# A change to a kernel

A Trainium2 kernel in raw Bass. Each change is traced through the code before it is run; then its result is given, and at the end why.

## The inputs

The reference program's inputs, by name, type and shape:

~~~text
x: float32 [4, 512, 256]
ctx_1024: float32 [4, 512, 256]
L0_xattn_wq: float32 [256, 256]
L0_xattn_bq: float32 [256]
L0_xattn_wk: float32 [256, 256]
L0_xattn_bk: float32 [256]
L0_xattn_wv: float32 [256, 256]
L0_xattn_bv: float32 [256]
L0_xattn_wo: float32 [256, 256]
L0_xattn_bo: float32 [256]
L0_ffn_routing_token: float32 [256]
L0_ffn_light_gamma: float32 [256]
L0_ffn_light_w1: float32 [256, 128]
L0_ffn_light_b1: float32 [128]
L0_ffn_light_w2: float32 [128, 256]
L0_ffn_light_b2: float32 [256]
L0_ffn_heavy_gamma: float32 [256]
L0_ffn_heavy_w1: float32 [256, 1024]
L0_ffn_heavy_b1: float32 [1024]
L0_ffn_heavy_w2: float32 [1024, 256]
L0_ffn_heavy_b2: float32 [256]
L1_xattn_W_reduce: float32 [256, 256]
L1_xattn_b_reduce: float32 [256]
L1_ffn_Wr: float32 [256, 8]
L1_ffn_router_bias: float32 [8]
L1_ffn_Wg: float32 [4, 256, 128]
L1_ffn_Wu: float32 [4, 256, 128]
L1_ffn_Wd: float32 [4, 128, 256]
L1_ffn_conv_w: float32 [4, 1, 256]
L1_ffn_conv_b: float32 [256]
L2_xattn_Wq: float32 [256, 256]
L2_xattn_Wk: float32 [256, 256]
L2_xattn_Wv: float32 [256, 256]
L2_xattn_Wp: float32 [256, 256]
L2_xattn_focusing_factor: float32 []
L2_ffn_router_w: float32 [256, 8]
L2_ffn_gate_w: float32 [8, 256, 256]
L2_ffn_up_w: float32 [8, 256, 256]
L2_ffn_down_w: float32 [8, 256, 256]
L2_ffn_shared_gate_w: float32 [256, 512]
L2_ffn_shared_up_w: float32 [256, 512]
L2_ffn_shared_down_w: float32 [512, 256]
L3_xattn_Wk1: float32 [256, 256]
L3_xattn_Wq1: float32 [256, 256]
L3_xattn_Wv1: float32 [256, 256]
L3_xattn_Wk2: float32 [256, 256]
L3_xattn_Wq2: float32 [256, 256]
L3_xattn_Wv2: float32 [256, 256]
L3_xattn_W1: float32 [256, 256]
L3_xattn_b1: float32 [256]
L3_xattn_W2: float32 [256, 256]
L3_xattn_b2: float32 [256]
L3_xattn_gamma: float32 [256]
L3_xattn_beta: float32 [256]
L3_ffn_w_gate: int32 [768, 256]
L3_ffn_w_up: int32 [768, 256]
L3_ffn_w_down: int32 [256, 768]
~~~

## The kernel

This version passes the check below. Parts that the changes do not touch are left out, as marked.

~~~python
from contextlib import ExitStack
from itertools import cycle
import concourse.bass as bass
from concourse import mybir
# ... lines 5 to 10 stand in the diff
P = 128
NB, S, D = 4, 512, 256
NT = S // P
# ... lines 14 to 16 left out
BIG = 3.0e38
# ... lines 18 to 29 left out
WGLOBAL = (None, None, 0, 256)
# ... lines 31 to 42 stand in the diff
    at, out = 0, {}
# ... lines 44 to 79 left out
FIRST = [
# ... lines 81 to 85 left out
    + [("rank", 5), ("kv", 4), ("rankx", 3), ("n2", 2), ("n2a", 2), ("xt2", 1.5), ("s1", 5), ("p1", 3), ("o1", 4),
       ("n3", 2), ("n3a", 2), ("xt3", 1.5), ("r3", 5), ("g0", 3.4), ("ct", 4), ("g1", 3.4), ("d0", 2), ("g2", 3.4),
       ("d1", 2), ("g3", 3.4), ("d2", 2), ("d3", 2)],
]
# ... lines 90 to 98 stand in the diff
    + [(f"m{m}", 3.4) for m in range(6)] + [("y70", 5), ("y71", 5)],
]
def merged(a, c):
    out = []
    for half, chunks in enumerate((a, c)):
        total, at = sum(w for _, w in chunks), 0
# ... lines 105 to 110 left out
def interleaved(first, second):
    for stage in range(NB + 1):
        run = [first(stage) if stage < NB else iter(()), second(stage - 1) if stage else iter(())]
        coming = [next(r, None) for r in run]
        for half, name in order_of(stage):
            if coming[half] == name:
# ... lines 117 to 123 stand in the diff
            return stack.enter_context(nc.sbuf_tensor(name, shape, dt))
        def sem(name):
            return stack.enter_context(nc.semaphore(name))
# ... lines 127 to 131 left out
        ring2 = sb("ring2", [P, NSLOT2, WIDE2])
# ... lines 133 to 138 left out
        def W2(b, i, at, n, k):
            return ring2[:, (len(PIECES2) * b + i) % NSLOT2, at:at + n].rearrange("p (k n) -> p k n", k=k)
# ... lines 141 to 146 left out
        def K(name):
            at, n = koff[name]
            return const[:, at:at + n]
        def KB(name):
            at, n = boff[name]
            return constb[:, at:at + n]
        x_ = sb("x", [P, 2, NT, D])
        xn = [sb(f"xn{i}", [P, NT, D]) for i in range(2)]
        xnT_ = [sb(f"xnT{i}", [P, 2, 4 + S]) for i in range(2)]
# ... lines 156 to 162 stand in the diff
        one = sb("one", [P, ONE])
        two_ = sb("two", [P, TWO])
        at_small = [0]
        def sm(n, shape=None):
            a = small[:, at_small[0]:at_small[0] + n]
            at_small[0] += n
            assert at_small[0] <= SMALL
            return a if shape is None else a.rearrange("p (a b) -> p a b", a=shape)
# ... lines 171 to 173 left out
            def take(self, n):
                a = self.t[:, self.at:self.at + n]
                self.at += n
                assert self.at <= self.size, self.at
                return a
        def v3(ap, a):
            return ap.rearrange("p (a b) -> p a b", a=a)
# ... lines 181 to 208 left out
        tb = [sm(64, NT) for _ in range(2)]
        t8 = [sm(32, NT) for _ in range(2)]
        tr = [sm(64, NT) for _ in range(2)]
        cw = [sm(40, NT) for _ in range(2)]
        c46 = [sm(NT) for _ in range(2)]
        fsum = [sm(NT) for _ in range(2)]
        psumm = [sm(NT) for _ in range(2)]
        fmax = [sm(NT) for _ in range(2)]
# ... lines 217 to 222 stand in the diff
        V0 = ar.take(NT * NH * 32).rearrange("p (t h n) -> p t h n", t=NT, h=NH)
# ... lines 224 to 234 left out
        ar = Area(one, ONE)
# ... lines 236 to 252 left out
        ar = Area(one, ONE)
# ... lines 254 to 256 left out
        ar = Area(one, ONE)
        sg3 = v3(ar.take(2 * S), 2)
        hid3 = v3(ar.take(2 * S), 2)
        taps = v3(ar.take(4 * P), 4)
# ... lines 261 to 266 stand in the diff
        y4 = v3(ar.take(NT * D), NT)
        yT4 = v3(ar.take(2 * S), 2)
        ym = fb
# ... lines 270 to 275 stand in the diff
        K6[0] = v3(ar.take(2 * S), 2)
        att = v3(ar.take(NT * D), NT)
        n1 = v3(ar.take(NT * D), NT)
        V6[0] = v3(ar.take(NT * D), NT)
        K6[1] = v3(ar.take(2 * S), 2)
        V6[1] = v3(ar.take(NT * D), NT)
        Q6 = v3(ar.take(2 * S), 2)
# ... lines 283 to 285 left out
        attT = K6[0]
        h6 = Q6
# ... lines 288 to 292 left out
        chunk2_loaded = [sem(f"chunk2_loaded{i}") for i in range(NSLOT2)]
        const_loaded = sem("const_loaded")
        constb_loaded = [sem(f"constb_loaded{i}") for i in range(2)]
        setup_done = sem("setup_done")
        setup_step = sem("setup_step")
# ... lines 298 to 337 left out
        sparse_ready = [sem(f"sparse_ready{i}") for i in range(2)]
# ... lines 339 to 344 stand in the diff
        globals_ready = sem("globals_ready")
# ... lines 346 to 352 left out
        def got(eng, key):
            eng.wait_ge(psum_filled[PLACE[key][0]], PLACE[key][1] + 1)
            return psb(key)
        def in_sbuf(eng, key):
            eng.wait_ge(psum_taken[PLACE[key][0]], PLACE[key][1] + 1)
# ... lines 358 to 360 left out
        def wait_piece2(eng, b, i):
            n = len(PIECES2) * b + i
            eng.wait_ge(chunk2_loaded[n % NSLOT2], 16 * (n // NSLOT2 + 1))
        def tok(t):
            return slice(t * P, (t + 1) * P)
        block = stack.enter_context(nc.Block())
        @block.tensor
        def _(pe):
            T = nc.tensor
            ident = K("ident")
            identb = KB("identb")
            def room(key, at):
                assert key not in PLACE, key
                PLACE[key] = (at, placed[at])
                if placed[at]:
                    pe.wait_ge(psum_taken[at], placed[at])
                placed[at] += 1
                return psb(key)
            def full(ins, key):
                ins.then_inc(psum_filled[bank(key)], 1)
            def mm(out_, lhs, rhs, ks, start=True, stop=True):
                ks = list(ks)
                for k in ks:
                    ins = T.matmul(out_, lhs(k), rhs(k), start=start and k == ks[0], stop=stop and k == ks[-1])
                return ins
# ... lines 386 to 410 left out
            def token_major(key, at, i, act_T, w, bias=None, idle=0):
                o = room(key, at)
                keep_clock(o, idle)
                for t in (2 * i, 2 * i + 1):
                    ot = o[:, (t % 2) * D:(t % 2 + 1) * D]
                    if bias is not None:
                        vector(ot, bias)
                    ins = mm(ot, lambda k: act_T[:, k, tok(t)], lambda k: w[:, k, :], range(2), start=bias is None)
                full(ins, key)
            def chan_major(key, at, w, c, act_T, idle=0):
                o = room(key, at)
                keep_clock(o, idle)
                full(mm(o, lambda k: w[:, k, c:c + P], lambda k: act_T[:, k, :], range(2)), key)
# ... lines 424 to 534 left out
            def first(b):
                alone = b == 0
                banks, hold = (cycle(range(7)), 7) if alone else (cycle(range(4)), 4)
                ctxT = ctxT_[:, b % 2, :, :]
# ... lines 539 to 690 left out
                def expert(e, at, n, k):
# ... lines 692 to 696 left out
                def down(e):
                    in_sbuf(pe, (b, "U3", e))
                    for i in range(2):
                        key = (b, "Y3", e, i)
                        o = room(key, next(banks))
                        for t in (2 * i, 2 * i + 1):
                            ins = T.matmul(o[:, (t % 2) * D:(t % 2 + 1) * D], hid3[:, e % 2, tok(t)],
                                           expert(e, 512, 256, 1)[:, 0, :], start=True, stop=True)
                        full(ins, key)
# ... lines 706 to 727 left out
            def second(b):
                alone = b == NB - 1
                banks = cycle(range(8)) if alone else cycle((5, 6, 7))
                ctxT = ctxT_[:, b % 2, :, :]
# ... lines 732 to 764 left out
                def down(e, i):
                    for f in range(2):
                        in_sbuf(pe, (b, "U5", e, f))
# ... lines 768 to 807 stand in the diff
                        yield "ab"[a] + str(t)
# ... lines 809 to 839 left out
                    if a == 0:
# ... lines 841 to 843 left out
                        transposed(b, "aT6", lambda t, h: att[:, t, h * P:(h + 1) * P], banks)
# ... lines 845 to 863 stand in the diff
                    yield f"m{m}"
                    if m == 0:
# ... lines 866 to 873 stand in the diff
                        for m in range(6):
                            in_sbuf(pe, (b, "U7", m))
                    key = (b, "Y7", i)
# ... lines 877 to 883 stand in the diff
        def _(sp):
            def load_ctxT(b):
                sp.dma_start(ctxT_[:, b % 2, :, :].rearrange("p t d -> p (t d)"),
                             ctxT_in[b * P:(b + 1) * P, :]).then_inc(ctxT_loaded[b % 2], 16)
            def load_ctxs(b):
                sp.dma_start(ctxs[:, :, :].rearrange("p t d -> p (t d)"), ctxs_in[b * P:(b + 1) * P, :]).then_inc(ctxs_loaded, 16)
            def load_x(b):
                sp.dma_start(x_[:, b % 2, :, :].rearrange("p t d -> p (t d)"), x_in[b * P:(b + 1) * P, :]).then_inc(x_loaded[b % 2], 16)
            def load_xn(b):
                sp.dma_start(xn[0][:, :, :].rearrange("p t d -> p (t d)"), x_in[b * P:(b + 1) * P, :]).then_inc(xn_loaded, 16)
            def load_piece1(n):
                i = n % len(PIECES1)
                if n < NB * len(PIECES1):
                    sp.dma_start(ring1[:, n % NSLOT1, 0:PIECES1[i]],
                                 first_in[i * P:(i + 1) * P, 0:PIECES1[i]]).then_inc(chunk1_loaded[n % NSLOT1], 16)
            def load_piece2(n):
                i = n % len(PIECES2)
# ... lines 901 to 910 stand in the diff
            sp.dma_start(const[:, :], const_in).then_inc(const_loaded, 16)
            load_xn(0)
            sp.dma_start(rows[:, :], rows_in).then_inc(const_loaded, 16)
            load_piece1(1)
            sp.dma_start(staged[:, 0:FIRSTB], constb_in[:, 0:FIRSTB]).then_inc(constb_loaded[0], 16)
            sp.dma_start(staged[:, FIRSTB:bn], constb_in[:, FIRSTB:bn]).then_inc(constb_loaded[1], 16)
            load_x(0)
            load_piece1(2)
# ... lines 919 to 926 stand in the diff
                if b >= 2:
                    sp.wait_ge(out_stored, 32 * (b - 1))
# ... lines 929 to 952 left out
                yield "d3"
# ... lines 954 to 987 stand in the diff
            interleaved(first, second)
            sp.wait_ge(out_stored, NB * 32)
        @block.gpsimd
        def _(pool):
            g = nc.gpsimd
            g.memset(eps6, 1e-6).then_inc(setup_step, 1)
            g.memset(mhalf, -0.5).then_inc(setup_step, 1)
            g.memset(onesk[:, :], 1.0 / K_EFF).then_inc(setup_step, 1)
            for i in range(2):
# ... lines 997 to 1003 stand in the diff
                n_step[0] += 1
                ins.then_inc(pool_step, 1)
                pool.wait_ge(pool_step, n_step[0])
            def rstd_of(b, half, n, eps):
                pool.wait_ge(ln_stats[half], NORMS[half] * b + n + 1)
                link(g.tensor_scalar(var[half], mv[half][:, :, 1], eps, None, ALU.add))
                g.tensor_tensor(rstd[half], var[half], mhalf, ALU.pow).then_inc(ln_rstd[half], 1)
                pool.wait_ge(ln_rstd[half], NORMS[half] * b + n + 1)
            def first(b):
                x = x_[:, b % 2, :, :]
                def add_row(name):
                    g.tensor_tensor(x, x, row(name, NT), ALU.add).then_inc(x_biased, 1)
# ... lines 1016 to 1068 left out
                g.tensor_scalar(rmsr, rmsr, 16.0, None, ALU.mult).then_inc(rms_ready, 1)
# ... lines 1070 to 1073 left out
                for i in range(4):
                    g.tensor_scalar(taps[:, i, :], K("ident"), col("convw", i), None, ALU.mult).then_inc(taps_ready, 1)
# ... lines 1076 to 1084 left out
            def second(b):
                yield "n4"
                rstd_of(b, 1, 0, 1e-5)
                yield "xt4"
# ... lines 1089 to 1095 stand in the diff
        @block.scalar
# ... lines 1097 to 1103 stand in the diff
                o = got(act, key)
                taken(A(dst, o if src is None else src(o), ACT.Copy), key)
            n_step = [0]
            def link(ins):
                n_step[0] += 1
                ins.then_inc(act_step, 1)
                act.wait_ge(act_step, n_step[0])
            def focus_abs(b, w, i):
                for j in range(2):
                    o = got(act, (b, w, j))
                    A(fa[i][:, 2 * j:2 * j + 2, :].rearrange("p t d -> p (t d)"), o, ACT.Abs, scale=0.01).then_inc(abs_ready[i], 1)
            def focus_log(b, w, i):
                in_sbuf(act, (b, w, 0))
                in_sbuf(act, (b, w, 1))
                A(fa[i], fb[i], ACT.Ln, bias=eps6).then_inc(log_ready[i], 1)
# ... lines 1119 to 1123 left out
            def first(b):
# ... lines 1125 to 1138 left out
                if b == 0:
                    yield "q0"
                    act.wait_ge(constb_loaded[0], 16)
                    A(constb[:, 0:FIRSTB], staged[:, 0:FIRSTB], ACT.Copy).then_inc(setup_done, 1)
# ... lines 1143 to 1216 left out
                A(score, kcol, ACT.Exp).then_inc(score_ready, 1)
# ... lines 1218 to 1230 left out
                for t in range(NT):
                    A(extra[:, t, :], xn[0][:, t, :], ACT.Relu, scale=cw[0][:, t, 7:8]).then_inc(extra_ready, 1)
# ... lines 1233 to 1238 left out
            def second(b):
# ... lines 1240 to 1254 left out
                copy((b, "xT5", 0), xnT[1][:, 0, :])
# ... lines 1256 to 1268 stand in the diff
                    taken(A(Q6[:, h, :], o, ACT.Copy, scale=scale), (b, "Q6", a, h))
# ... lines 1270 to 1304 left out
                for m in range(2):
                    o = got(act, (b, "h6", m))
# ... lines 1307 to 1314 stand in the diff
                for m in range(6):
# ... lines 1316 to 1320 left out
            interleaved(first, second)
        @block.vector
# ... lines 1323 to 1329 stand in the diff
            def link(ins):
                n_step[0] += 1
                ins.then_inc(dve_step, 1)
                dve.wait_ge(dve_step, n_step[0])
# ... lines 1334 to 1337 left out
            def copy(key, dst):
                taken(V.tensor_copy(dst, got(dve, key)), key)
            def norm_stats(half, src):
                for t in range(NT):
                    n_step[0] += 1
                    V.bn_stats(stats[half][:, t, :], src[:, t, :]).then_inc(dve_step, 1)
                for t in range(NT):
                    dve.wait_ge(dve_step, n_step[0] - NT + 1 + t)
                    ins = V.bn_aggr(mv[half][:, t, :], stats[half][:, t, :])
                ins.then_inc(ln_stats[half], 1)
            def normalised(b, half, n, src, dst):
# ... lines 1349 to 1351 left out
                for t in range(NT):
                    V.tensor_scalar(dst[:, t, :], src[:, t, :], mv[half][:, t, 0:1], rstd[half][:, t:t + 1],
                                    ALU.subtract, ALU.mult).then_inc(xn_ready[half], 1)
            def centred(b, n, src, dst):
                dve.wait_ge(ln_stats[1], NORMS[1] * b + n + 1)
                for t in range(NT):
                    n_step[0] += 1
                    V.scalar_tensor_tensor(dst[:, t, :], src[:, t, :], mv[1][:, t, 0:1], row("gamma"),
                                           ALU.subtract, ALU.mult).then_inc(dve_step, 1)
                return n_step[0]
            def scaled(b, n, dst, done):
                idx = NORMS[1] * b + n
                dve.wait_ge(ln_rstd[1], idx + 1)
                for t in range(NT):
                    dve.wait_ge(dve_step, done - NT + 1 + t)
# ... lines 1367 to 1369 left out
            def weighted(key_of, scalar, x, i):
                key = key_of(i)
                o = two(got(dve, key))
                for t in (2 * i, 2 * i + 1):
                    ins = V.scalar_tensor_tensor(x[:, t, :], o[:, t % 2, :], scalar(t), x[:, t, :], ALU.mult, ALU.add)
                taken(ins, key)
                in_sbuf(dve, key)
            def x_plus(x, key, i):
                xs = flat(x[:, 2 * i:2 * i + 2, :])
                taken(V.tensor_tensor(xs, xs, got(dve, key), ALU.add), key)
            def gated(gkey, ukey, sg, dst):
                in_sbuf(dve, gkey)
                o = got(dve, ukey)
                taken(V.tensor_tensor(dst, sg, o, ALU.mult), ukey)
            def top2(half):
                for t in range(NT):
                    ins = V.max(t8[half][:, t, :], tb[half][:, t, 0:8])
                link(ins)
                link(V.memset(t8[half][:, :, 2:8], BIG))
                for t in range(NT):
                    ins = V.match_replace(tr[half][:, t, 0:14], t8[half][:, t, :], tb[half][:, t, 0:14], -BIG)
                link(ins)
                link(V.tensor_scalar(tr[half][:, :, 0:8], tr[half][:, :, 0:8], -2.9e38, None, ALU.is_le))
                link(V.tensor_tensor(cw[half][:, :, 0:8], tr[half][:, :, 0:8], sc[half], ALU.mult))
# ... lines 1394 to 1603 left out
                    V.scalar_tensor_tensor(hH[:, 2 * t + 1, :], krow, kcol[:, t:t + 1], KB("ge")[:, w:w + S], ALU.is_gt,
                                           ALU.mult, accum_out=rk2[:, t:t + 1]).then_inc(rank_ready, 1)
# ... lines 1606 to 1694 left out
            def second(b):
# ... lines 1696 to 1734 left out
                c5, s5 = c46[1], sc[1]
# ... lines 1736 to 1741 left out
                link(V.reduce_sum(c5, s5, AX_X))
# ... lines 1743 to 1759 stand in the diff
                normalised(b, 1, 2, x, xb)
# ... lines 1761 to 1773 left out
                for a in range(2):
                    for t in range(NT + 2):
# ... lines 1776 to 1785 left out
                        if t < NT:
                            n = (t + 1) * P if a == 0 else S
                            o = got(dve, (b, "S6", a, t))
                            V.reduce_max(nm4[1][:, t:t + 1], o[:, 0:n], AX_X, negate=True).then_inc(max6_ready, 1)
# ... lines 1790 to 1807 left out
                    taken(V.tensor_tensor(n1[:, 2 * i:2 * i + 2, :], o, n2[:, 2 * i:2 * i + 2, :], ALU.add), (b, "f6", i))
# ... lines 1809 to 1832 left out
def _constants(np):
# ... lines 1834 to 1838 left out
    rope = np.zeros((P, S), np.float32)
# ... lines 1840 to 1846 left out
    c["ident"] = np.eye(P, dtype=np.float32)
    bm = np.zeros((P, 136), np.float32)
# ... lines 1849 to 1854 stand in the diff
    blocked &= ~((i < 16) | (j < 16))
# ... lines 1856 to 1873 left out
def _layout(np, i):
    def rows_of(w):
        return w.reshape(-1, P, w.shape[1]).transpose(1, 0, 2).reshape(P, -1)
# ... lines 1877 to 1898 left out
    pieces1 += [[rows_of(heavy1[:, c * 512:(c + 1) * 512]), rows_of(heavy2[c * 512:(c + 1) * 512])] for c in range(2)]
    pieces1 += [l1[0:2], l1[2:4]]
# ... lines 1901 to 1907 stand in the diff
        out = np.zeros((len(pieces) * P, wide), np.float32)
        for j, piece in enumerate(pieces):
            out[j * P:(j + 1) * P, 0:widths[j]] = np.concatenate(piece, 1)
        return out
    wint = []
    for m in range(3):
        part = slice(256 * m, 256 * m + 256)
# ... lines 1915 to 1932 left out
    return {
        "x": i["x"].reshape(NB, NT, P, D).transpose(0, 2, 1, 3).reshape(-1, NT * D),
# ... lines 1935 to 1941 stand in the diff
        "const": const, "constb": constb}
# ... lines 1943 to 1957 left out
~~~

## The check

Each version is built for the chip and then run in the instruction-level simulator with its race detector on. The run must end, and the outputs must be finite and agree with the reference within bounds. A version can fail by a data race, a semaphore race, a deadlock, NaN or inf, wrong values, a read of memory that it has not written, or a refusal by the build. The simulator fills memory that was never written with NaN and refuses most reads of bytes that still belong to an earlier tile. The race detector takes semaphore waits and drains, with what follows from them, as order. Queue order serves between TensorE's matmuls and transposes, except in the row-tile case below; on another engine it does not order a compute instruction's write after an earlier compute instruction's read, whatever the distance. It also counts as data races, when nothing orders them, two engines on one PSUM bank and 32-partition quadrant, reads included; two matmuls from different row tiles of one tiling mode into one bank and quadrant; and two Pool instructions in which different Q7 cores both read or both write the same 16 partitions, the cores being counted from each operand's start partition. A wait on an engine's compute instruction covers its earlier compute instructions. Most reads of SBUF or PSUM bytes last written under another tensor's name are refused, padding included.

## Change 1, to the kernel above

~~~diff
--- before.py
+++ after.py
@@ -5,6 +5,7 @@
 F32 = mybir.dt.float32
 BF16 = mybir.dt.bfloat16
 I32 = mybir.dt.int32
+U32 = mybir.dt.uint32
 ALU = mybir.AluOpType
 ACT = mybir.ActivationFunctionType
 AX_X = mybir.AxisListType.X
@@ -31,12 +32,14 @@
 NSLOT1, WIDE1 = 3, 2048
 PIECES1 = (1536, 2048, 2048, 2048, 2048, 1536, 1536)
 NSLOT2, WIDE2 = 4, 1536
-PIECES2 = (1024,) + (1536,) * 10 + (1536, 1536, 1024) + (1536,) * 3
+NE, NTILE = 8, 15
+SHARED1, TILE1, LAST1 = 1, 3, 3 + NTILE
+PIECES2 = (1024,) + (1536,) * (2 + NTILE) + (1536, 1536, 1024) + (1536,) * 3
 COLS = [("bq", 4), ("bk", 4), ("lgam", 2), ("hgam", 2), ("lb1", 1), ("hb1", 8), ("bred", 2),
         ("convw", 8), ("b1", 2), ("focus", 1)]
 ROWS = [("bv", 256), ("bo", 256), ("lb2", 256), ("hb2", 256), ("convb", 256), ("b2", 256),
         ("gamma", 256), ("beta", 256), ("rt", 256), ("rbias", 8), ("l1r", 16), ("l2r", 16)]
-CONST = [("rope", 512), ("fold", 128), ("ident", 128), ("bmask", 136)]
+CONST = [("rope", 512), ("fold", 128), ("ident", 128), ("bmask", 136), ("tiles", NTILE * NE)]
 CONSTB = [("identb", 128), ("mask0", WMASK), ("causal", 128), ("band", 4 * KEYW), ("lt", 896), ("ge", 896)]
 FIRSTB = 128 + WMASK
 def offsets(table):
@@ -90,9 +93,9 @@
 SECOND = [
     [("n4", 2), ("n4a", 2), ("xt4", 1.5), ("qp", 4)] + [(f"qf{i}", w) for i, w in FOCUS]
     + [("qt", 1.5), ("y", 5), ("yt", 1.5), ("o4", 4), ("n5", 2), ("n5a", 2), ("xt5", 1.5), ("r5", 3)],
-    [("g0", 3.4), ("r5b", 3)]
-    + [c for e in range(10) for c in ([(f"g{e}", 3.4)] if e else []) + [(f"u{e}", 3.4)]
-       + ([(f"y{e - 1}0", 1.8), (f"y{e - 1}1", 1.8)] if e else [])] + [("y90", 1.8), ("y91", 1.8)],
+    [("g8", 3.4), ("r5b", 2), ("u8", 3.4), ("s5", 2), ("g9", 3.4), ("s5b", 1), ("u9", 3.4), ("s5c", 1),
+     ("y80", 1.8), ("y81", 1.8), ("y90", 1.8), ("y91", 1.8)]
+    + [(f"t{j}", 3.2) for j in range(NTILE + 2)] + [("gather", 4), ("joined", 4)],
     [("n6", 2), ("k61", 3.4), ("v61", 3.4), ("n6a", 2), ("xt6", 1.5), ("kq0", 3.4), ("kq1", 3.4), ("v60", 3.4)]
     + [(f"a{t}", 3) for t in range(NT + 2)] + [("at", 2), ("q61", 3.4)] + [(f"b{t}", 4) for t in range(NT + 2)]
     + [("n6b", 3), ("nt", 2), ("h6", 3), ("f6", 4), ("n6c", 3), ("n6d", 2), ("n7", 2), ("n7a", 2), ("xt7", 1.5)]
@@ -117,7 +120,7 @@
                 coming[half] = next(run[half], None)
         assert coming == [None, None], coming
 NORMS = (4, 7)
-def network(nc, x_in, ctxT_in, ctxs_in, first_in, second_in, wint_in, cols_in, rows_in, const_in, constb_in, out):
+def network(nc, x_in, ctxT_in, ctxs_in, first_in, second_in, experts_in, wint_in, cols_in, rows_in, const_in, constb_in, out):
     stack = ExitStack()
     with stack:
         def sb(name, shape, dt=F32):
@@ -156,7 +159,7 @@
         xnT = [t[:, :, 4:4 + S] for t in xnT_]
         ctxT_ = sb("ctxT", [P, 2, 2, S])
         ctxs = sb("ctxs", [P, 5, D])
-        SMALL = 1020
+        SMALL = 1490
         small = sb("small", [P, SMALL])
         onesk = sb("onesk", [P, P])
         ONE, TWO = 13568, 10240
@@ -217,6 +220,20 @@
         fco = [sm(NT) for _ in range(2)]
         kvm = sm(2 * 136, 2)
         zr = sm(16, 2)
+        chosen = sm(NT * NE, NT)
+        place = sm(NT * NE, NT)
+        equal = sm(NT * NE, NT)
+        slotf = sm(2 * NT, 2)
+        gain = sm(2 * NT, 2)
+        tiles_of = sm(NE)
+        upto = sm(4 * 16, 4)
+        owner = sm(NTILE * NE, NTILE)
+        ownerf = sm(NTILE)
+        chosenb = sb("chosenb", [P, NT * NE], BF16)
+        slots = sb("slots", [P, 2 * NT], U32)
+        owners = sb("owners", [1, NTILE], I32)
+        slots_in = nc.dram_tensor("slots_in", (NTILE * P, D), F32, kind="Internal").ap()
+        slots_out = nc.dram_tensor("slots_out", (NTILE * P, D), F32, kind="Internal").ap()
         ar = Area(one, ONE)
         Kf = v3(ar.take(NG * KROW), NG)
         Qr = v3(ar.take(NG * S), NG)
@@ -261,6 +278,7 @@
         conv = ar.take(S)
         extra = v3(ar.take(NT * D), NT)
         staged = two_[:, 0:bn]
+        zeros = two_[:, 4096:4096 + NTILE * D]
         ar = Area(two_, TWO)
         yin[1], yout[1], fa[1], fb[1], top8[1] = focus_space(ar)
         qsT = v3(ar.take(2 * S), 2)
@@ -270,6 +288,12 @@
         ar = Area(two_, TWO)
         sg5 = v3(ar.take(2 * S), 2)
         hid5 = ar.take(4 * S).rearrange("p (e f n) -> p e f n", e=2, f=2)
+        xg = v3(ar.take(NTILE * D), NTILE)
+        xgT = ar.take(2 * 2 * P).rearrange("p (a k n) -> p a k n", a=2, k=2)
+        sgt = v3(ar.take(2 * 2 * P), 2)
+        hidt = v3(ar.take(2 * 2 * P), 2)
+        yt = v3(ar.take(3 * D), 3)
+        yg = two_[:, 0:2 * NT * D].rearrange("p (c t d) -> p c t d", c=2, t=NT)
         ar = Area(two_, TWO)
         K6 = [None, None]
         V6 = [None, None]
@@ -339,6 +363,15 @@
         max6_ready = sem("max6_ready")
         h6_ready = sem("h6_ready")
         wint_ready = sem("wint_ready")
+        slots_cleared = sem("slots_cleared")
+        slots_ready = sem("slots_ready")
+        scattered = sem("scattered")
+        rows_loaded = sem("rows_loaded")
+        ytile_stored = sem("ytile_stored")
+        gathered = sem("gathered")
+        cleared = sem("cleared")
+        chosen_ready = sem("chosen_ready")
+        gate_ready = sem("gate_ready")
         dve_step = sem("dve_step")
         act_step = sem("act_step")
         vg_ready = sem("vg_ready")
@@ -768,40 +801,85 @@
                     key = (b, "Y5", e, i)
                     o = room(key, next(banks))
                     for t in (2 * i, 2 * i + 1):
-                        ins = mm(o[:, (t % 2) * D:(t % 2 + 1) * D], lambda f: hid5[:, e % 2, f, tok(t)],
-                                 lambda f: W2(b, 1 + e, 1024, 512, 2)[:, f, :], range(2))
+                        ins = mm(o[:, (t % 2) * D:(t % 2 + 1) * D], lambda f: hid5[:, e, f, tok(t)],
+                                 lambda f: W2(b, SHARED1 + e, 1024, 512, 2)[:, f, :], range(2))
                     full(ins, key)
-                for e in range(10):
-                    for name, at in (("G5", 0), ("U5", 512)):
-                        yield ("g" if at == 0 else "u") + str(e)
-                        wait_piece2(pe, b, 1 + e)
-                        for f in range(2):
-                            chan_major((b, name, e, f), next(banks), W2(b, 1 + e, at, 512, 2), f * P, xnT[1])
-                    for i in range(2 if e else 0):
-                        yield f"y{e - 1}{i}"
-                        down(e - 1, i)
-                for i in range(2):
-                    yield f"y9{i}"
-                    down(9, i)
+                def shared(e, name, at):
+                    wait_piece2(pe, b, SHARED1 + e)
+                    for f in range(2):
+                        chan_major((b, name, e, f), next(banks), W2(b, SHARED1 + e, at, 512, 2), f * P, xnT[1])
+                yield "g8"
+                shared(0, "G5", 0)
+                yield "u8"
+                shared(0, "U5", 512)
+                yield "s5"
+                if b == 0:
+                    pe.wait_ge(setup_done, 2)
+                pe.wait_ge(chosen_ready, b + 1)
+                key = (b, "rank5")
+                o = room(key, next(banks))
+                upto_and, ones = KB("ge")[:, 384:512], KB("ge")[:, 768:896]
+                for t in range(NT + 1):
+                    for q in range(min(t + 1, NT)):
+                        ins = T.matmul(o[:, t * NE:(t + 1) * NE], upto_and if q == t else ones,
+                                       chosenb[:, q * NE:(q + 1) * NE], start=(q == 0), stop=(q == min(t, NT - 1)))
+                full(ins, key)
+                yield "g9"
+                shared(1, "G5", 0)
+                yield "u9"
+                shared(1, "U5", 512)
+                for e in range(2):
+                    for i in range(2):
+                        yield f"y{8 + e}{i}"
+                        down(e, i)
+                for j in range(NTILE + 2):
+                    yield f"t{j}"
+                    if j < NTILE:
+                        if j % 5 == 0:
+                            pe.wait_ge(rows_loaded, 16 * (3 * b + j // 5 + 1))
+                        key = (b, "XT", j)
+                        o = room(key, next(banks))
+                        for h in range(2):
+                            ins = T.transpose(o[:, tok(h)], xg[:, j, h * P:(h + 1) * P], ident)
+                        full(ins, key)
+                    if 1 <= j <= NTILE:
+                        r = j - 1
+                        wait_piece2(pe, b, TILE1 + r)
+                        in_sbuf(pe, (b, "XT", r))
+                        key = (b, "GU", r)
+                        o = room(key, next(banks))
+                        for part in range(2):
+                            w = W2(b, TILE1 + r, 512 * part, 512, 2)
+                            for f in range(2):
+                                ins = mm(o[:, 2 * P * part + f * P:2 * P * part + (f + 1) * P],
+                                         lambda k: w[:, k, f * P:(f + 1) * P], lambda k: xgT[:, r % 2, k, :], range(2))
+                        full(ins, key)
+                    if j >= 2:
+                        r = j - 2
+                        in_sbuf(pe, (b, "GU", r))
+                        key = (b, "YT", r)
+                        o = room(key, next(banks))
+                        full(mm(o[:, 0:D], lambda f: hidt[:, r % 2, tok(f)],
+                                lambda f: W2(b, TILE1 + r, 1024, 512, 2)[:, f, :], range(2)), key)
                 yield "k61"
-                wait_piece2(pe, b, 12)
+                wait_piece2(pe, b, LAST1 + 1)
                 for h in range(2):
-                    chan_major((b, "K6", 1, h), next(banks), W2(b, 12, 0, 512, 2), h * P, ctxT)
+                    chan_major((b, "K6", 1, h), next(banks), W2(b, LAST1 + 1, 0, 512, 2), h * P, ctxT)
                 yield "v61"
                 for i in range(2):
-                    token_major((b, "V6", 1, i), next(banks), i, ctxT, W2(b, 12, 1024, 512, 2))
+                    token_major((b, "V6", 1, i), next(banks), i, ctxT, W2(b, LAST1 + 1, 1024, 512, 2))
                 yield "xt6"
                 normed_T(b, 6, 1, 2, banks)
                 for h in range(2):
                     yield f"kq{h}"
                     if h == 0:
-                        wait_piece2(pe, b, 11)
+                        wait_piece2(pe, b, LAST1)
                         both_taken(b, "xT6")
-                    chan_major((b, "K6", 0, h), next(banks), W2(b, 11, 0, 512, 2), h * P, xnT[1])
-                    chan_major((b, "Q6", 0, h), next(banks), W2(b, 11, 512, 512, 2), h * P, xnT[1])
+                    chan_major((b, "K6", 0, h), next(banks), W2(b, LAST1, 0, 512, 2), h * P, xnT[1])
+                    chan_major((b, "Q6", 0, h), next(banks), W2(b, LAST1, 512, 512, 2), h * P, xnT[1])
                 yield "v60"
                 for i in range(2):
-                    token_major((b, "V6", 0, i), next(banks), i, xnT[1], W2(b, 11, 1024, 512, 2))
+                    token_major((b, "V6", 0, i), next(banks), i, xnT[1], W2(b, LAST1, 1024, 512, 2))
                 for a in range(2):
                     pairs, sums = (cycle(range(6)), (6, 7)) if alone else (cycle((5, 6)), (7, 7))
                     for t in range(NT + 2):
@@ -845,19 +923,19 @@
                         yield "q61"
                         both_taken(b, "aT6")
                         for h in range(2):
-                            chan_major((b, "Q6", 1, h), next(banks), W2(b, 12, 512, 512, 2), h * P, attT)
+                            chan_major((b, "Q6", 1, h), next(banks), W2(b, LAST1 + 1, 512, 512, 2), h * P, attT)
                 yield "nt"
                 pe.wait_ge(xn_ready[1], NT * (NORMS[1] * b + 5))
                 transposed(b, "nT6", lambda t, h: n2[:, t, h * P:(h + 1) * P], banks)
                 yield "h6"
-                wait_piece2(pe, b, 13)
+                wait_piece2(pe, b, LAST1 + 2)
                 both_taken(b, "nT6")
                 for m in range(2):
-                    chan_major((b, "h6", m), next(banks), W2(b, 13, 0, 512, 2), m * P, attT)
+                    chan_major((b, "h6", m), next(banks), W2(b, LAST1 + 2, 0, 512, 2), m * P, attT)
                 yield "f6"
                 pe.wait_ge(h6_ready, 2 * (b + 1))
                 for i in range(2):
-                    token_major((b, "f6", i), next(banks), i, h6, W2(b, 13, 512, 512, 2), "b2")
+                    token_major((b, "f6", i), next(banks), i, h6, W2(b, LAST1 + 2, 512, 512, 2), "b2")
                 yield "xt7"
                 normed_T(b, 7, 1, 6, banks, 46 * idle)
                 for m in range(6):
@@ -866,8 +944,8 @@
                         both_taken(b, "xT7")
                     if m % 2 == 0:
                         pe.wait_ge(wint_ready, 3 * b + m // 2 + 1)
-                    chan_major((b, "G7", m), next(banks), W2(b, 14 + m // 2, 0, 512, 2), m % 2 * P, xnT[1])
-                    chan_major((b, "U7", m), next(banks), W2(b, 14 + m // 2, 512, 512, 2), m % 2 * P, xnT[1])
+                    chan_major((b, "G7", m), next(banks), W2(b, LAST1 + 3 + m // 2, 0, 512, 2), m % 2 * P, xnT[1])
+                    chan_major((b, "U7", m), next(banks), W2(b, LAST1 + 3 + m // 2, 512, 512, 2), m % 2 * P, xnT[1])
                 for i in range(2):
                     yield f"y7{i}"
                     if i == 0:
@@ -877,7 +955,7 @@
                     o = room(key, next(banks))
                     for t in (2 * i, 2 * i + 1):
                         ins = mm(o[:, (t % 2) * D:(t % 2 + 1) * D], lambda m: hid7[:, m, tok(t)],
-                                 lambda m: W2(b, 14 + m // 2, 1024, 512, 2)[:, m % 2, :], range(6))
+                                 lambda m: W2(b, LAST1 + 3 + m // 2, 1024, 512, 2)[:, m % 2, :], range(6))
                     full(ins, key)
             interleaved(first, second)
         @block.sync
@@ -901,10 +979,17 @@
                 if n >= NB * len(PIECES2):
                     return
                 to = ring2[:, n % NSLOT2, 0:PIECES2[i]]
-                if i < 14:
+                if i < TILE1:
                     sp.dma_start(to, second_in[i * P:(i + 1) * P, 0:PIECES2[i]]).then_inc(chunk2_loaded[n % NSLOT2], 16)
+                elif i < LAST1:
+                    expert = sp.value_load(owners[0:1, i - TILE1:i - TILE1 + 1], min_val=0, max_val=NE - 1)
+                    sp.dma_start(to, experts_in[bass.ds(expert * P, P), :]).then_inc(chunk2_loaded[n % NSLOT2], 16)
+                elif i < LAST1 + 3:
+                    i -= NTILE
+                    sp.dma_start(to, second_in[i * P:(i + 1) * P, 0:PIECES2[i + NTILE]]).then_inc(chunk2_loaded[n % NSLOT2], 16)
                 else:
-                    sp.dma_start(to.bitcast(I32), wint_in[(i - 14) * P:(i - 13) * P, :]).then_inc(chunk2_loaded[n % NSLOT2], 16)
+                    i -= LAST1 + 3
+                    sp.dma_start(to.bitcast(I32), wint_in[i * P:(i + 1) * P, :]).then_inc(chunk2_loaded[n % NSLOT2], 16)
             load_ctxT(0)
             load_piece1(0)
             sp.dma_start(cols[:, :], cols_in).then_inc(const_loaded, 16)
@@ -919,8 +1004,10 @@
             load_ctxs(0)
             load_ctxT(1)
             load_x(1)
-            for n in range(NSLOT2):
+            for n in range(TILE1):
                 load_piece2(n)
+            sp.wait_ge(cleared, 1)
+            sp.dma_start(slots_in.rearrange("(p n) d -> p (n d)", p=P), zeros).then_inc(slots_cleared, 16)
             def first(b):
                 n = len(PIECES1) * b + NSLOT1
                 yield "n0"
@@ -954,34 +1041,48 @@
                 got(sp, (b, "Y3", 3, 1))
                 load_piece1(n + 6)
             def second(b):
-                n = len(PIECES2) * b + NSLOT2
+                n = len(PIECES2) * b
                 x = x_[:, b % 2, :, :]
-                yield "o4"
-                got(sp, (b, "O4", 1))
-                load_piece2(n)
-                for e in range(10):
-                    yield f"y{e}1"
+                yield "s5b"
+                sp.wait_ge(slots_ready, b + 1)
+                load_piece2(n + TILE1)
+                load_piece2(n + TILE1 + 1)
+                yield "s5c"
+                sp.wait_ge(scattered, 16 * 2 * NT * (b + 1))
+                for c in range(3):
+                    sp.dma_start(xg[:, 5 * c:5 * c + 5, :], slots_in[5 * c * P:5 * (c + 1) * P, :].rearrange(
+                        "(t p) d -> p t d", p=P)).then_inc(rows_loaded, 16)
+                for e in range(2):
+                    yield f"y{8 + e}1"
                     got(sp, (b, "Y5", e, 1))
-                    load_piece2(n + 1 + e)
+                    load_piece2(n + TILE1 + 2 + e)
+                for j in range(2, NTILE + 2):
+                    yield f"t{j}"
+                    r = j - 2
+                    got(sp, (b, "YT", r))
+                    load_piece2(n + TILE1 + NSLOT2 + r)
+                    in_sbuf(sp, (b, "YT", r))
+                    sp.dma_start(slots_out[r * P:(r + 1) * P, :], yt[:, r % 3, :]).then_inc(ytile_stored, 16)
+                n += NSLOT2
                 yield "v61"
                 got(sp, (b, "V6", 1, 1))
                 if b < NB - 2:
                     load_ctxT(b + 2)
                 yield "v60"
                 got(sp, (b, "V6", 0, 1))
-                load_piece2(n + 11)
+                load_piece2(n + LAST1)
                 yield "q61"
                 got(sp, (b, "Q6", 1, 1))
-                load_piece2(n + 12)
+                load_piece2(n + LAST1 + 1)
                 yield "f6"
                 got(sp, (b, "f6", 1))
-                load_piece2(n + 13)
+                load_piece2(n + LAST1 + 2)
                 for i in range(2):
                     yield f"y7{i}"
                     got(sp, (b, "Y7", i))
                     if i:
-                        for p in range(14, 17):
-                            load_piece2(n + p)
+                        for p in range(2):
+                            load_piece2(n + LAST1 + 3 + p)
                     in_sbuf(sp, (b, "Y7", i))
                     sp.dma_start(out[b * P:(b + 1) * P, i * 512:(i + 1) * 512],
                                  x[:, 2 * i:2 * i + 2, :].rearrange("p t d -> p (t d)")).then_inc(out_stored, 16)
@@ -997,7 +1098,10 @@
                 g.memset(xnT_[i][:, :, 0:4], 0.0).then_inc(setup_step, 1)
                 g.memset(cw[i].rearrange("p t e -> p (t e)"), 1.0).then_inc(setup_step, 1)
                 g.memset(tb[i].rearrange("p t e -> p (t e)"), BIG).then_inc(setup_step, 1)
-            pool.wait_ge(setup_step, 9)
+            g.memset(upto.rearrange("p a n -> p (a n)"), 0.0).then_inc(setup_step, 1)
+            pool.wait_ge(setup_step, 10)
+            g.memset(zeros, 0.0).then_inc(cleared, 1)
+            pool.wait_ge(cleared, 1)
             pool.wait_ge(const_loaded, 48)
             n_step = [0]
             def link(ins):
@@ -1089,7 +1193,25 @@
                 got(pool, (b, "xT4", 0))
                 g.memset(yin[1][:, :, :, 16:19], 1.0).then_inc(q_ones_ready, 1)
                 pool.wait_ge(q_ones_ready, b + 1)
-                for n, name in enumerate(("n5", "n6", "n6a_", "n6b", "n6c", "n7"), 1):
+                yield "n5"
+                rstd_of(b, 1, 1, 1e-5)
+                yield "s5b"
+                pool.wait_ge(slots_ready, b + 1)
+                if b == 0:
+                    pool.wait_ge(slots_cleared, 16)
+                for c in range(2):
+                    for t in range(NT):
+                        at = NT * c + t
+                        g.indirect_dma_start(slots_in[:, :], bass.IndirectOffsetOnAxis(slots[:, at:at + 1], 0),
+                                             xn[1][:, t, :], None).then_inc(scattered, 16)
+                yield "gather"
+                pool.wait_ge(ytile_stored, 16 * NTILE * (b + 1))
+                for c in range(2):
+                    for t in range(NT):
+                        at = NT * c + t
+                        g.indirect_dma_start(yg[:, c, t, :], None, slots_out[:, :],
+                                             bass.IndirectOffsetOnAxis(slots[:, at:at + 1], 0)).then_inc(gathered, 16)
+                for n, name in enumerate(("n6", "n6a_", "n6b", "n6c", "n7"), 2):
                     yield "b0" if name == "n6a_" else name
                     rstd_of(b, 1, n, 1e-3 if 3 <= n <= 5 else 1e-5)
             interleaved(first, second)
@@ -1097,7 +1219,7 @@
         def _(act):
             A = nc.scalar.activation
             act.wait_ge(const_loaded, 48)
-            act.wait_ge(setup_step, 9)
+            act.wait_ge(setup_step, 10)
             def taken(ins, key):
                 ins.then_inc(psum_taken[bank(key)], 1)
             def copy(key, dst, src=None):
@@ -1256,13 +1378,25 @@
                 yield "r5"
                 in_sbuf(act, (b, "RT5"))
                 A(sc[1].rearrange("p t e -> p (t e)"), sc[1].rearrange("p t e -> p (t e)"), ACT.Exp).then_inc(router_exp, 1)
-                for e in range(10):
-                    yield f"g{e}"
+                for e in range(2):
+                    yield f"g{8 + e}"
                     for f in range(2):
                         o = got(act, (b, "G5", e, f))
                         if e:
                             in_sbuf(act, (b, "U5", e - 1, f))
                         taken(A(sg5[:, f, :], o, ACT.Silu), (b, "G5", e, f))
+                for j in range(NTILE + 2):
+                    yield f"t{j}"
+                    if j < NTILE:
+                        copy((b, "XT", j), xgT[:, j % 2, :, :].rearrange("p k n -> p (k n)"), lambda o: o[:, 0:2 * P])
+                    if 1 <= j <= NTILE:
+                        r = j - 1
+                        A(sgt[:, r % 2, :], got(act, (b, "GU", r))[:, 0:2 * P], ACT.Silu).then_inc(gate_ready, 1)
+                    if j >= 2:
+                        r = j - 2
+                        if r >= 3:
+                            act.wait_ge(ytile_stored, 16 * (NTILE * b + r - 2))
+                        copy((b, "YT", r), yt[:, r % 3, :], lambda o: o[:, 0:D])
                 scale = float(S) ** -0.5
                 def q_scaled(a, h):
                     o = got(act, (b, "Q6", a, h))
@@ -1307,8 +1441,8 @@
                     taken(A(v6[:, m, :], o, ACT.Identity, bias=col("b1", m)), (b, "h6", m))
                 yield "n6d"
                 for p in range(3):
-                    wait_piece2(act, b, 14 + p)
-                    slot = ring2[:, (len(PIECES2) * b + 14 + p) % NSLOT2, :]
+                    wait_piece2(act, b, LAST1 + 3 + p)
+                    slot = ring2[:, (len(PIECES2) * b + LAST1 + 3 + p) % NSLOT2, :]
                     A(slot, slot.bitcast(I32), ACT.Copy, scale=1.0 / 127.0).then_inc(wint_ready, 1)
                 yield "xt7"
                 copy((b, "xT7", 0), xnT[1][:, 0, :])
@@ -1323,7 +1457,7 @@
         def _(dve):
             V = nc.vector
             dve.wait_ge(const_loaded, 48)
-            dve.wait_ge(setup_step, 9)
+            dve.wait_ge(setup_step, 10)
             def taken(ins, key):
                 ins.then_inc(psum_taken[bank(key)], 1)
             n_step = [0]
@@ -1743,17 +1877,69 @@
                 link(V.reciprocal(c5, c5))
                 link(V.tensor_tensor(s5, s5, c5.unsqueeze(2).broadcast_to([P, NT, 8]), ALU.mult))
                 link(V.tensor_copy(tb[1][:, :, 0:8], s5))
-                top2(1)
-                for e in range(10):
-                    yield f"u{e}"
-                    for f in range(2):
-                        gated((b, "G5", e, f), (b, "U5", e, f), sg5[:, f, :], hid5[:, e % 2, f, :])
-                    for i in range(2 if e else 0):
-                        yield f"y{e - 1}{i}"
-                        weighted(lambda i: (b, "Y5", e - 1, i), lambda t: cw[1][:, t, e - 1:e], x, i)
-                for i in range(2):
-                    yield f"y9{i}"
-                    weighted(lambda i: (b, "Y5", 9, i), lambda t: cw[1][:, t, 9:10], x, i)
+                for t in range(NT):
+                    ins = V.max(t8[1][:, t, :], tb[1][:, t, 0:8])
+                link(ins)
+                link(V.memset(t8[1][:, :, 2:8], BIG))
+                for t in range(NT):
+                    ins = V.match_replace(tr[1][:, t, 0:14], t8[1][:, t, :], tb[1][:, t, 0:14], -BIG)
+                link(ins)
+                link(V.tensor_scalar(chosen, tr[1][:, :, 0:8], -2.9e38, None, ALU.is_le))
+                V.tensor_copy(chosenb[:, :], chosen.rearrange("p t e -> p (t e)")).then_inc(chosen_ready, 1)
+                cw5 = cw[1][:, :, 0:8]
+                link(V.tensor_tensor(cw5, chosen, s5, ALU.mult))
+                for f in range(2):
+                    if f == 0:
+                        yield "u8"
+                    gated((b, "G5", 0, f), (b, "U5", 0, f), sg5[:, f, :], hid5[:, 0, f, :])
+                yield "s5"
+                o = got(dve, (b, "rank5"))
+                total = o[:, NT * NE:(NT + 1) * NE]
+                link(V.tensor_scalar(tiles_of, total, 0.0, None, ALU.is_gt))
+                for full_ones in (1, 2, 3):
+                    link(V.scalar_tensor_tensor(tiles_of, total, float(P * full_ones), tiles_of, ALU.is_gt, ALU.add))
+                link(V.tensor_copy(upto[:, 0, 8:16], tiles_of))
+                for s, step in enumerate((1, 2, 4)):
+                    link(V.tensor_tensor(upto[:, s + 1, 8:16], upto[:, s, 8:16], upto[:, s, 8 - step:16 - step], ALU.add))
+                link(V.tensor_scalar(tiles_of, upto[:, 3, 7:15], float(P), None, ALU.mult))
+                taken(V.tensor_tensor(place, o[:, 0:NT * NE].rearrange("p (t e) -> p t e", t=NT),
+                                      tiles_of.unsqueeze(1).broadcast_to([P, NT, NE]), ALU.add), (b, "rank5"))
+                link(V.tensor_tensor(owner[0:1, :, :], upto[0:1, 3, 8:16].unsqueeze(1).broadcast_to([1, NTILE, NE]),
+                                     K("tiles")[0:1, :].rearrange("p (j e) -> p j e", j=NTILE), ALU.is_le))
+                link(V.reduce_sum(ownerf[0:1, :], owner[0:1, :, :], AX_X))
+                in_sbuf(dve, (b, "rank5"))
+                link(V.tensor_scalar(owners[0:1, :], ownerf[0:1, :], float(NE - 1), None, ALU.min))
+                link(V.tensor_tensor(place, place, chosen, ALU.mult))
+                V.reduce_max(slotf[:, 1, :], place, AX_X)
+                link(V.reduce_sum(slotf[:, 0, :], place, AX_X))
+                link(V.tensor_tensor(slotf[:, 0, :], slotf[:, 0, :], slotf[:, 1, :], ALU.subtract))
+                V.tensor_scalar(slots[:, :], slotf.rearrange("p c t -> p (c t)"), -1.0, None, ALU.add).then_inc(slots_ready, 1)
+                for c in range(2):
+                    link(V.tensor_tensor(equal, place, slotf[:, c, :].unsqueeze(2).broadcast_to([P, NT, NE]), ALU.is_equal))
+                    link(V.tensor_tensor(equal, equal, cw5, ALU.mult))
+                    link(V.reduce_sum(gain[:, c, :], equal, AX_X))
+                yield "u9"
+                for f in range(2):
+                    gated((b, "G5", 1, f), (b, "U5", 1, f), sg5[:, f, :], hid5[:, 1, f, :])
+                for e in range(2):
+                    for i in range(2):
+                        yield f"y{8 + e}{i}"
+                        x_plus(x, (b, "Y5", e, i), i)
+                        in_sbuf(dve, (b, "Y5", e, i))
+                for j in range(1, NTILE + 1):
+                    yield f"t{j}"
+                    r = j - 1
+                    dve.wait_ge(gate_ready, NTILE * b + r + 1)
+                    key = (b, "GU", r)
+                    taken(V.tensor_tensor(hidt[:, r % 2, :], sgt[:, r % 2, :], got(dve, key)[:, 2 * P:4 * P], ALU.mult), key)
+                yield "joined"
+                for c in range(2):
+                    for t in range(NT):
+                        dve.wait_ge(gathered, 16 * (2 * NT * b + NT * c + t + 1))
+                        n_step[0] += 1
+                        V.scalar_tensor_tensor(x[:, t, :], yg[:, c, t, :], gain[:, c, t:t + 1], x[:, t, :],
+                                               ALU.mult, ALU.add).then_inc(dve_step, 1)
+                    dve.wait_ge(dve_step, n_step[0])
                 yield "n6"
                 norm_stats(1, x)
                 yield "n6a"
@@ -1849,6 +2035,7 @@
     bm[:, :P] = r[:, None] // DK == r[None] // DK
     bm[:, P:] = r[:, None] // DK == np.arange(8)[None]
     c["bmask"] = bm
+    c["tiles"] = np.broadcast_to(np.repeat(np.arange(NTILE, dtype=np.float32), NE)[None], (P, NTILE * NE))
     i = np.arange(S)[:, None]
     j = np.arange(S)[None]
     blocked = (np.abs(i - j) > 128) | (j > i)
@@ -1901,7 +2088,7 @@
     gate, up, down = i["L2_ffn_gate_w"], i["L2_ffn_up_w"], i["L2_ffn_down_w"]
     sgate, sup, sdown = i["L2_ffn_shared_gate_w"], i["L2_ffn_shared_up_w"], i["L2_ffn_shared_down_w"]
     pieces2 = [[w["w2q"], w["w2p"]]]
-    pieces2 += [[rows_of(gate[e]), rows_of(up[e]), rows_of(down[e])] for e in range(8)]
+    experts = [np.concatenate([rows_of(gate[e]), rows_of(up[e]), rows_of(down[e])], 1) for e in range(NE)]
     pieces2 += [[rows_of(sgate[:, f]), rows_of(sup[:, f]), rows_of(sdown[f])] for f in (slice(0, 256), slice(256, 512))]
     pieces2 += [[w["k1"], w["q1"], w["v1"]], [w["k2"], w["q2"], w["v2"]], [w["f1"], w["f2"]]]
     def piled(pieces, widths, wide):
@@ -1935,7 +2122,8 @@
         "ctxT": ctx.reshape(NB, S, 2, P).transpose(0, 3, 2, 1).reshape(-1, 2 * S),
         "ctxs": shifted.reshape(NB, 5, P, D).transpose(0, 2, 1, 3).reshape(-1, 5 * D),
         "first": piled(pieces1, PIECES1, WIDE1),
-        "second": piled(pieces2, PIECES2[:14], WIDE2),
+        "second": piled(pieces2, PIECES2[:TILE1] + PIECES2[LAST1:LAST1 + 3], WIDE2),
+        "experts": np.concatenate(experts, 0),
         "wint": np.concatenate(wint, 0),
         "cols": np.concatenate([c[n] for n, _ in COLS], 1),
         "rows": np.concatenate(rows, 1),
~~~

### Trace

**Step 1. The hunks in order.**
- A U32 name is added. PIECES2 goes to 1 + 17 + 3 + 3 = 24 pieces: 0 for w2, 1 and 2 shared, 3 to 17 tiles, 18 to 20 attention and f, 21 to 23 wint.
- CONST gains "tiles", 120 columns. The SECOND order is rewritten, and the network gains `experts_in`.
- SMALL becomes 1490. New small tiles, `chosenb`, `slots`, `owners` and DRAM `slots_in`/`slots_out` appear.
- `zeros` is `two_[:, 4096:7936]`. In `two_` there are also xg, xgT, sgt, hidt, yt and yg.
- Nine semaphores are new: `slots_cleared`, `slots_ready`, `scattered`, `rows_loaded`, `ytile_stored`, `gathered`, `cleared`, `chosen_ready`, `gate_ready`.
- PE gets the rank matmuls and a tile pipeline. SP gets register-addressed loads, a DRAM clear, row loads and tile stores.
- Pool gets the zero memset, scatters and gathers. ACT gets XT/YT copies and Silu. DVE gets the slot arithmetic and the join.
- The host gets the tile table and the expert array.

**Step 2. Space.** The new `sm` takes are 96 + 8 + 8 + 8 + 64 + 120 + 15 = 319, against growth of 470. Area two holds 1024 + 2048 + 3840 + 512 + 512 + 512 + 768 = 9216, under TWO = 10240. The total SBUF sum cannot be formed from the printed lines; growth is about 2.5 KB.

**Step 3. Ring order.** 24 is a multiple of 4, so piece i uses slot i % 4. The start loads 0, 1, 2. "s5b" loads 3 and 4: slot 3 held the previous batch's piece 23, read by Y7, and slot 0 held piece 0, read before rank5. "y81" loads 5 after shared piece 1; "y91" loads 6 after 2. At t2, r = 0, piece 7 follows YT 0, the last read of piece 3. At t9, r = 7, piece 14 follows piece 10. At t16, r = 14, piece 21 follows piece 17. Then 22 follows 18, 23 follows 19, 24 follows 20, and 25, 26 follow 21, 22. Every slot is released by its last reader, and the next "s5b" starts at 27.

**Step 4. Slot arithmetic.** Do the ranks fit 15 tiles? Two choices for 512 tokens give 1024 rows. Eight experts need at most 8 + 7 = 15 tiles. `tiles_of` is the count over 0, 128, 256, 384, a ceiling. Shifts 1, 2, 4 over `upto` read zero columns 0:8, written by `g.memset(upto...)`. `upto[:, 3, 7:15]` is the exclusive start. `place` is one-based, and the -1.0 in `slots` corrects it. The owner counts starts at or below j, limited to 7. Max and sum minus max give two distinct slots. The values agree.

**Step 5. rank5 in PSUM.** Each 8-column group finishes before the next one starts. A later start clears bank bits but not data, as the Trainium skill's PSUM page says, and no closed group accumulates again. The room and `taken` calls balance.

**Step 6. Tile pipeline.** At t0 PE issues XT 0; at t1 XT 1 and GU 0; at t2 XT 2, GU 1, YT 0. Can ACT overwrite xgT slot 0 for XT 2 while GU 0 reads it? `got` XT 2 follows GU 0 in TensorE order. sgt slot 0 for GU 2 follows YT 0, which waited `in_sbuf` GU 0, so DVE has read it. hidt slot 0 for GU 2 also follows YT 0. In the GU bank, ACT reads first and DVE waits `gate_ready` before reading. At t16 only YT 14 remains. No bank conflict appears.

**Step 7. Semaphores with several DMAs in flight.** SP issues three row loads, all incrementing `rows_loaded`; PE at j = 0 waits 16 and at j = 5 waits 32. The Trainium skill's DMA page warns that with two DMAs on one semaphore, the later one's early engine completions can fill the count. The eight `gathered` DMAs with waits 16, 32, ... have the same form, as does `ytile_stored` with `r - 2`. On hardware these intermediate waits are unsound. A checker that orders increments on one queue might accept them, so this stays a possible semaphore race.

**Step 8. Setup counts.** Pool's `setup_step` is 3 + 6 + 1 = 10, and all three waits say 10. `cleared` comes from Pool before it needs SP, so SP's `wait_ge(cleared, 1)` ends.

**Step 9. Who releases `zeros`?** SP issues `sp.dma_start(slots_in..., zeros).then_inc(slots_cleared, 16)`, which reads `two_[:, 4096:7936]`. The name `slots_cleared` is new. Its only wait is Pool's, `if b == 0: pool.wait_ge(slots_cleared, 16)`, at "s5b" of `second(0)`. What writes those bytes before that? `focus_space(ar)` lays yin[1], yout[1], fa[1], fb[1], top8[1] in `two_`, followed by qsT, y4 and yT4. fa and fb are each NT * D = 1024 wide, and qsT, y4 and yT4 add 1024 each, so with yin and yout the focus half extends well past column 4096. These are written by ACT, DVE and Pool at "xt4", "qp", "qf", "qt", "y" and "yt", all before "n5" and hence before "s5b".

**Step 10. Does an indirect wait order them?** ACT and DVE wait for PSUM fills, Pool's setup and ring or input loads; none is the clearing DMA's completion. `cleared` orders the memset before the DMA, not the DMA before later writes. Later SP loads do increment semaphores that PE waits on, but the Trainium skill says completion is not FIFO per issuing engine, so those do not prove that the clear has finished reading. The write after that DMA's read is unordered. The exact focus offsets are left out, though the widths above make overlap close to unavoidable.

**Step 11. The memset against staged.** `staged = two_[:, 0:bn]`, with bn = 128 + WMASK + 128 + 4 * KEYW + 1792. If it passed 4096, Pool's memset would also cross the constant load. WMASK and KEYW are left out, so this is not decided.

**Step 12. Remaining accesses.** `yg` covers sg5 and part of hid5. The gather waits for all 15 stores, which follow every Y5 matmul. `slots_in` rows for unused places are zero or old finite rows. `owners` is written before `slots_ready`, which SP waits for before `value_load`. The eight scatters name disjoint rows within one DRAM tensor, and SP waits for all of them with 16 * 8 * (b + 1).

**Step 13. Weighing.** The tile path, ring and arithmetic hold. The earliest exposed fault is the clearing DMA's read of `zeros`, whose completion nobody awaits before the focus stage rewrites `two_`. The shared-count waits of step 7 come later, at t0 and after. The forecast is a data race on `two_`, with a semaphore race as the runner-up; a pass remains possible if the detector takes one queue's DMAs as ordered.

Verdict before the run: it fails with a data race (chance of passing: 32 in 100).

### Result

The version failed with a semaphore race.

~~~text
SemaphoreRace: PE (I-1719) waits for semaphore $183 rows_loaded >= 16, which can be met by SP (I-8053) (incremented it to 16) and also by SP (I-8055) (incremented it to 48): on hardware the wait may pass after either.
~~~

## Trying a fix

Step 7 found it: three SP loads share `rows_loaded`, so PE's `>= 16` admits I-8053 or I-8055. `gathered` and the `r - 2` waits on `ytile_stored` repeat the slip. Each needs one semaphore per load or slot, or a full count. Step 9's unawaited clear is closed too.

~~~diff
--- before.py
+++ after.py
@@ -367,6 +367,6 @@
         slots_ready = sem("slots_ready")
         scattered = sem("scattered")
-        rows_loaded = sem("rows_loaded")
-        ytile_stored = sem("ytile_stored")
+        rows_loaded = [sem(f"rows_loaded{i}") for i in range(3)]
+        ytile_stored = [sem(f"ytile_stored{i}") for i in range(3)]
         gathered = sem("gathered")
         cleared = sem("cleared")
@@ -837,5 +837,5 @@
                     if j < NTILE:
                         if j % 5 == 0:
-                            pe.wait_ge(rows_loaded, 16 * (3 * b + j // 5 + 1))
+                            pe.wait_ge(rows_loaded[j // 5], 16 * (b + 1))
                         key = (b, "XT", j)
                         o = room(key, next(banks))
@@ -1009,4 +1009,5 @@
             sp.wait_ge(cleared, 1)
             sp.dma_start(slots_in.rearrange("(p n) d -> p (n d)", p=P), zeros).then_inc(slots_cleared, 16)
+            sp.wait_ge(slots_cleared, 16)
             def first(b):
                 n = len(PIECES1) * b + NSLOT1
@@ -1052,5 +1053,5 @@
                 for c in range(3):
                     sp.dma_start(xg[:, 5 * c:5 * c + 5, :], slots_in[5 * c * P:5 * (c + 1) * P, :].rearrange(
-                        "(t p) d -> p t d", p=P)).then_inc(rows_loaded, 16)
+                        "(t p) d -> p t d", p=P)).then_inc(rows_loaded[c], 16)
                 for e in range(2):
                     yield f"y{8 + e}1"
@@ -1063,5 +1064,5 @@
                     load_piece2(n + TILE1 + NSLOT2 + r)
                     in_sbuf(sp, (b, "YT", r))
-                    sp.dma_start(slots_out[r * P:(r + 1) * P, :], yt[:, r % 3, :]).then_inc(ytile_stored, 16)
+                    sp.dma_start(slots_out[r * P:(r + 1) * P, :], yt[:, r % 3, :]).then_inc(ytile_stored[r % 3], 16)
                 n += NSLOT2
                 yield "v61"
@@ -1206,5 +1207,6 @@
                                              xn[1][:, t, :], None).then_inc(scattered, 16)
                 yield "gather"
-                pool.wait_ge(ytile_stored, 16 * NTILE * (b + 1))
+                for i in range(3):
+                    pool.wait_ge(ytile_stored[i], 16 * (NTILE // 3) * (b + 1))
                 for c in range(2):
                     for t in range(NT):
@@ -1396,5 +1398,5 @@
                         r = j - 2
                         if r >= 3:
-                            act.wait_ge(ytile_stored, 16 * (NTILE * b + r - 2))
+                            act.wait_ge(ytile_stored[r % 3], 16 * (NTILE // 3 * b + r // 3))
                         copy((b, "YT", r), yt[:, r % 3, :], lambda o: o[:, 0:D])
                 scale = float(S) ** -0.5
@@ -1934,7 +1936,7 @@
                     taken(V.tensor_tensor(hidt[:, r % 2, :], sgt[:, r % 2, :], got(dve, key)[:, 2 * P:4 * P], ALU.mult), key)
                 yield "joined"
+                dve.wait_ge(gathered, 16 * 2 * NT * (b + 1))
                 for c in range(2):
                     for t in range(NT):
-                        dve.wait_ge(gathered, 16 * (2 * NT * b + NT * c + t + 1))
                         n_step[0] += 1
                         V.scalar_tensor_tensor(x[:, t, :], yg[:, c, t, :], gain[:, c, t:t + 1], x[:, t, :],
~~~

Each load third has its own semaphore, each `yt` slot's next store follows ACT's wait, and the join waits for all eight gathers. Fifteen tiles give five stores per slot and batch, so the counts close. SP's new wait needs only Pool's setup and precedes the loads that gate the focus stage. Four more semaphores should fit. The risk is a hidden fault: eight unordered scatters into `slots_in`, or `zeros` crossing `staged`, whose width is not printed. Chance of passing: 66 in 100.

The patched version passed the check.

The patched version passed, so the split semaphores and the full gather count cure the fault; it was not run on a chip. The join gives up its overlap with later gathers. "Step 9's unawaited clear" is inexact: Pool waits for it at "s5b". That the new wait "precedes the loads that gate the focus stage" is not true of every load: `load_piece2(0)`, which brings `w2q` and `w2p`, is issued before it. For the first-half pieces loaded inside `first(0)` it is likely only, since some of those lines are left out.

## Why change 1 failed

The rule that step 7 took from the DMA page decides it: engines finish independently, so a later DMA's early completions can fill a shared count. On a chip `T.transpose` could then read tiles of `xg` that had not fully landed. Before the change the printed piece loads used one semaphore per ring slot, reloaded after its last reader, and `const_loaded` was awaited at its full 48.

The trace in hindsight. Step 7 had the cause and the page's warning, then left it as possible because a checker "might accept them", an assumption that no printed line supports. Step 13 ranked it below the `zeros` race and said that the tile path holds, although the racing waits are in that path.

Step 10 dismisses an order too quickly. It used the non-FIFO completion of DMAs to say that the clear's read is not ordered, but reads and writes differ: within one queue of one DMA engine, a later packet's write comes after an earlier packet's read. Nothing is ordered across engines, so the rule holds engine by engine; the clear and the SP loads of 128 partitions likely spread over the same 16. Later SP loads awaited by PE during `first(0)` may therefore put the clear's read before the focus stage. The failing run reported no race on `two_`, and the patched version adds a wait there. Step 9's overlap is plausible, but its offsets were never computed.

Step 4 misread one line without effect on the verdict: `owner` compares `upto[0:1, 3, 8:16]`, the inclusive ends of the experts' tiles, with j, so it counts ends at or below j and not starts.

To carry over. When several DMAs increment one semaphore, look, for each wait, at the increments that it does not count. Such an increment is safe when it is ordered after the wait, or after the increments that the wait counted; when it is ordered after neither, it is a semaphore race. A semaphore for each DMA in flight, or a wait for the full count, removes it.
